# A change to a kernel

A Trainium2 kernel in Tile for eight cores. Each change is traced through the code before it is run; then its result is given, and at the end why.

## The inputs

From the reference program:

~~~python
kernel_name = 'mk_cond_resid_d1_seqx_r4_d7d879'
_drawn_inputs = setup_float32
def setup_float32(seed: int=0):
    np.random.seed(seed)
    _w = jnp.asarray
    def _rec_inputs():
        import jax
        import jax.numpy as jnp
        _rk = jax.random.key(0)
        x = -0.0005207 + 1.001 * jax.random.normal(jax.random.fold_in(_rk, 1), (16, 256, 256), jnp.float32)
        _lenS = 256 - jax.random.randint(jax.random.fold_in(_rk, 7), (16,), 0, max(1, 256 // 4) + 1, jnp.int32)
        _lenS2 = 256 - jax.random.randint(jax.random.fold_in(_rk, 8), (16,), 0, max(1, 256 // 4) + 1, jnp.int32)
        fside_Bx8_0 = jax.random.uniform(jax.random.fold_in(_rk, 11), (16, 8), jnp.float32, 0.0, 0.556406)
        condB_sharedgateprob = jax.random.uniform(jax.random.fold_in(_rk, 12), (16,), jnp.float32, 0.0, 0.794948)
        return (x, fside_Bx8_0, condB_sharedgateprob)
    x, fside_Bx8_0, condB_sharedgateprob = _rec_inputs()
    def _L0_cond_setup():
        import jax, jax.numpy as jnp
        import numpy as np
        E, B, S, D, F = (8, 2, 256, 256, 1024)
        key = jax.random.key(0)
        ks = jax.random.split(key, 9)
        sc_d = 1.0 / np.sqrt(D)
        sc_f = 1.0 / np.sqrt(F)
        hidden_states = jax.random.normal(ks[0], (B, S, D), dtype=jnp.float32)
        gating_probs = jax.nn.softmax(jax.random.normal(ks[1], (B, E), dtype=jnp.float32), axis=-1)
        shared_gate_prob = jax.nn.sigmoid(jax.random.normal(ks[2], (B, 1), dtype=jnp.float32))
        Wg = jax.random.normal(ks[3], (E, D, F), dtype=jnp.float32) * sc_d
        Wu = jax.random.normal(ks[4], (E, D, F), dtype=jnp.float32) * sc_d
        Wd = jax.random.normal(ks[5], (E, F, D), dtype=jnp.float32) * sc_f
        Sg = jax.random.normal(ks[6], (D, F), dtype=jnp.float32) * sc_d
        Su = jax.random.normal(ks[7], (D, F), dtype=jnp.float32) * sc_d
        Sd = jax.random.normal(ks[8], (F, D), dtype=jnp.float32) * sc_f
        return {'hidden_states': hidden_states, 'gating_probs': gating_probs, 'shared_gate_prob': shared_gate_prob, 'Wg': Wg, 'Wu': Wu, 'Wd': Wd, 'Sg': Sg, 'Su': Su, 'Sd': Sd}
    _L0_cond_all = _L0_cond_setup()
    _L0_cond_in = {k: v for k, v in _L0_cond_all.items() if k in ('Wg', 'Wu', 'Wd', 'Sg', 'Su', 'Sd')}
    del _L0_cond_all
    return {'x': x, 'fside_Bx8_0': fside_Bx8_0, 'condB_sharedgateprob': condB_sharedgateprob, 'L0_cond_Wg': _L0_cond_in['Wg'], 'L0_cond_Wu': _L0_cond_in['Wu'], 'L0_cond_Wd': _L0_cond_in['Wd'], 'L0_cond_Sg': _L0_cond_in['Sg'], 'L0_cond_Su': _L0_cond_in['Su'], 'L0_cond_Sd': _L0_cond_in['Sd']}
def setup_float32(seed=0):
    import zlib
    import numpy as np
    out = dict(_drawn_inputs(seed))
    spreads = {}
    factors = {}
    for name, (base, spread) in spreads.items():
        noise = np.random.default_rng([zlib.crc32(name.encode()), seed]).standard_normal(out[name].shape)
        drawn = base * np.exp(spread * noise) if base else spread * noise
        out[name] = jnp.asarray(drawn.astype(out[name].dtype))
    for name, factor in factors.items():
        out[name] = (out[name] * factor).astype(out[name].dtype)
    return out
def setup_inputs():
    return {k: jnp.asarray(v).astype(jnp.bfloat16) for k, v in setup_float32(0).items()}
~~~

## The kernel

This version passes the check below.

~~~python
from contextlib import ExitStack
from concourse import mybir, masks
from concourse.libnrt import PhysicalAddress, logical_to_physical_core_id
from concourse.kernels.custom_comms.operand import get_peer_info
BF = mybir.dt.bfloat16
F32 = mybir.dt.float32
ACT = mybir.ActivationFunctionType
ALU = mybir.AluOpType
ENG = mybir.EngineType
E, F, D = 9, 1024, 256
GROUPS = [list(range(8))]
QUARTERS = [slice(d, d + 64) for d in (0, 128, 64, 192)]
TAIL = 24
LEAD = 1
def input_shard_spec():
    s = ("core_a", "core_b", "hbm")
    return {"x": (s, None, None), "fside_Bx8_0": (s, None), "condB_sharedgateprob": (s,)}
def gather_to_rank0(tc, cc, pieces, waits):
    for arm in tc.SwitchCoreId([ENG.Pool, ENG.SP]):
        node = arm.pa.node_id
        base = arm.logical - arm.logical % 8
        r = arm.logical - base
        pa0 = PhysicalAddress.from_phys(logical_to_physical_core_id(base, node), node_id=node)
        if r:
            peer = get_peer_info(arm.pa, pa0)
            for sem, _, parts, _ in pieces:
                for src, dst in parts:
                    cc.remote_dma(dst(r), src, remote_sem=sem, local_sem=sem, pid=pa0.pnc,
                                  routing_id=pa0.rid, dma_engine_mask=peer.peer_dma_mask)
            for sem, _, parts, _ in pieces:
                cc.wait_inc(sem, bin(peer.peer_dma_mask).count("1") * len(parts),
                            acquire_for_writing=[src for src, _ in parts], block_collective=True)
        else:
            total = 0
            for k in range(1, 8):
                pk = PhysicalAddress.from_phys(logical_to_physical_core_id(base + k, node), node_id=node)
                total += bin(get_peer_info(pk, pa0).peer_dma_mask).count("1")
            for k, piece in enumerate(pieces):
                piece[3](True)
                if k == 0:
                    cc.wait_entry_barrier(synchronizes=[p[1] for p in pieces])
                for sem, sent in waits:
                    if sent[-1] is piece:
                        cc.wait_inc(sem, total * sum(len(p[2]) for p in sent), acquire=[p[1] for p in sent])
                        for p in sent:
                            p[3](False)
def kernel(tc, ins, outs):
    nc = tc.nc
    out = outs[0].rearrange("b s d -> (b s) d").rearrange("(r q p) d -> p r q d", r=8, p=128)
    xrows = ins["x"].rearrange("b s d -> (b s) d")
    x = ins["x"].rearrange("b s d -> (b s) d").rearrange("(q p) d -> p q d", p=128)
    Wg, Wu, Wd = ins["L0_cond_Wg"], ins["L0_cond_Wu"], ins["L0_cond_Wd"]
    Sg, Su, Sd = ins["L0_cond_Sg"], ins["L0_cond_Su"], ins["L0_cond_Sd"]
    with ExitStack() as ctx:
        const = ctx.enter_context(tc.sbuf_pool(name="const", bufs=1))
        work = ctx.enter_context(tc.sbuf_pool(name="work", bufs=5))
        keep = ctx.enter_context(tc.sbuf_pool(name="keep", bufs=1))
        pg = ctx.enter_context(tc.psum_pool(name="pg", bufs=3))
        pu = ctx.enter_context(tc.psum_pool(name="pu", bufs=3))
        pacc = ctx.enter_context(tc.psum_pool(name="pacc", bufs=2))
        xs = const.tile([128, 4, D], BF, name="xs")
        wg = [const.tile([128, 2, F], BF, name=f"wg{e}") for e in range(E)]
        wu = [const.tile([128, 2, F], BF, name=f"wu{e}") for e in range(E)]
        wd = [const.tile([128, 8, D], BF, name=f"wd{e}") for e in range(E)]
        gsrc = [(Wg[e] if e < 8 else Sg).rearrange("(c p) f -> p c f", p=128) for e in range(E)]
        usrc = [(Wu[e] if e < 8 else Su).rearrange("(c p) f -> p c f", p=128) for e in range(E)]
        dsrc = [(Wd[e] if e < 8 else Sd).rearrange("(c p) f -> p c f", p=128) for e in range(E)]
        gp = const.tile([128, 2, 8], BF, name="gp")
        sg = const.tile([128, 2], BF, name="sg")
        ident = const.tile([128, 128], BF, name="ident")
        warm = const.tile([128, 128], BF, name="warm")
        xq0 = const.tile([128, D], BF, name="xq0")
        xq1 = const.tile([128, 128], BF, name="xq1")
        every = [const.tile([128, 7, 2 - i, D], BF, name=f"every{i}") for i in range(2)]
        every_h = const.tile([64, 7, D], BF, name="every_h")
        every_q = [const.tile([32, 7, D], BF, name=f"every_q{i}") for i in range(2)]
        arrivals = (*every_q[::-1], every_h, *every[::-1])
        def load_gu(e, lo, hi):
            f = slice(lo * 128, hi * 128)
            nc.sync.dma_start(out=wg[e][:, :, f], in_=gsrc[e][:, :, f])
            nc.sync.dma_start(out=wu[e][:, :, f], in_=usrc[e][:, :, f])
        def load_d(e, lo, hi):
            nc.sync.dma_start(out=wd[e][:, lo:hi], in_=dsrc[e][:, lo:hi])
        xT = const.tile([128, 2, 2, 128], BF, name="xT")
        xT2 = const.tile([128, 2, 2, 128], BF, name="xT2")
        with tc.manual_schedule(engines={ENG.SP, ENG.Pool, ENG.Activation}):
            nc.gpsimd.dma_start(out=gp[:].rearrange("p b e -> p (b e)"),
                                in_=ins["fside_Bx8_0"].rearrange("b e -> (b e)").partition_broadcast(128))
            nc.gpsimd.dma_start(out=sg[:], in_=ins["condB_sharedgateprob"][:].partition_broadcast(128))
            masks.make_identity(nc, ident[:])
            nc.sync.dma_start(out=xs[:, 0], in_=x[:, 0])
            load_gu(0, 0, 2)
            nc.sync.dma_start_transpose(out=xT[:, 1], in_=xrows[128:256])
            nc.vector.memset(warm[:], 0.0)
            nc.vector.memset(xq0[96:128], 0.0)
            nc.scalar.activation(out=wg[0][:, 0, 256:257], in_=warm[:, 0:1], func=ACT.Silu)
            nc.scalar.dma_start(out=wg[0][:, :, 256:512], in_=gsrc[0][:, :, 256:512])
            nc.scalar.dma_start(out=wu[0][:, :, 256:512], in_=usrc[0][:, :, 256:512])
            for c in range(4, 8, 2):
                load_gu(0, c, c + 2)
                load_d(0, c - 4, c - 2)
            load_gu(1, 0, 2)
            load_d(0, 4, 6)
            load_gu(1, 2, 4)
            load_d(0, 6, 8)
            load_d(1, 0, 4)
            load_gu(1, 4, 8)
            load_d(1, 4, 8)
            for c in range(0, 8, 4):
                load_gu(2, c, c + 4)
                load_d(2, c, c + 4)
            for e in range(3, E):
                load_gu(e, 0, 8)
                for c in range(0, 8, 4):
                    load_d(e, c, c + 4)
                if e == 3:
                    for q in range(2):
                        nc.sync.dma_start_transpose(out=xT2[:, q], in_=xrows[256 + q * 128:384 + q * 128])
                    for q in range(1, 4):
                        nc.sync.dma_start(out=xs[:, q], in_=x[:, q])
                    nc.sync.dma_start(out=xq0[64:96], in_=xrows[448:480])
                    for dh in range(2):
                        nc.sync.dma_start(out=xq1[64 + dh * 32:96 + dh * 32],
                                          in_=xrows[480:512, dh * 128:(dh + 1) * 128])
        coef = const.tile([128, 2, E], F32, name="coef")
        om = const.tile([128, 2], F32, name="om")
        items = [(p, e, c0) for p in range(2) for e in range(E) for c0 in range(0, 8, 2)]
        a, b = items[:36], items[36:]
        state = {}
        def project(dst, w, it, q=None):
            p, e, c0 = it
            xt = (xT, xT2)[p]
            if it == (0, 0, 0):
                for k in range(2):
                    for j in range(2):
                        nc.tensor.matmul(dst[:, j, q * 128:(q + 1) * 128], w[:, k, j * 128:(j + 1) * 128],
                                         xt[:, q, k], start=j + k + q == 0, stop=k == 1, skip_group_check=True)
                return
            for j in range(2):
                for k in range(2):
                    nc.tensor.matmul(dst[:, j, :], w[:, k, (c0 + j) * 128:(c0 + j + 1) * 128],
                                     xt[:, :, k], start=k == 0, stop=k == 1)
        def gate_up(it):
            p, e, c0 = it
            g = pg.tile([128, 2, 256], F32, name="g")
            u = pu.tile([128, 2, 256], F32, name="u")
            if it == (0, 0, 0):
                for q in range(2):
                    project(g, wg[e], it, q)
                    project(u, wu[e], it, q)
            else:
                project(g, wg[e], it)
            s = work.tile([128, 2, 256], BF, name="s")
            nc.scalar.activation(out=s[:], in_=g[:], func=ACT.Silu)
            if it != (0, 0, 0):
                project(u, wu[e], it)
            if p:
                h = keep.tile([128, 2, 256], BF, name=f"h{e}_{c0}")
            else:
                h = work.tile([128, 2, 256], BF, name="h")
            nc.vector.scalar_tensor_tensor(out=h[:], in0=u[:], scalar=coef[:, p, e:e + 1], in1=s[:],
                                           op0=ALU.mult, op1=ALU.mult)
            state[it] = h
        def down(it, acc, q0, nq):
            p, e, c0 = it
            h = state[it]
            for j in range(2):
                for q in range(nq):
                    t = (q0 + q) % 2 * 128
                    nc.tensor.matmul(acc[:, q, :], h[:, j, t:t + 128], wd[e][:, c0 + j, :],
                                     start=e == 0 and c0 + j + q == 0, stop=e == E - 1 and c0 + j == 7,
                                     skip_group_check=True)
        def down_by_parity(it, acc, t):
            p, e, c0 = it
            h = state[it]
            for j in range(2):
                for o in range(0, 64, 32):
                    nc.tensor.matmul(acc[j * 64 + o:j * 64 + o + 32, :], h[:, j, t + o:t + o + 32], wd[e][:, c0 + j, :],
                                     start=e == 0 and c0 == 0, stop=e == E - 1 and c0 == 6, skip_group_check=True)
        def down_by_fours(pair, acc, t):
            for i, it in enumerate(pair):
                p, e, c0 = it
                h = state[it]
                for j in range(2):
                    o = i * 64 + j * 32
                    nc.tensor.matmul(acc[o:o + 32, :], h[:, j, t:t + 32], wd[e][:, c0 + j, :],
                                     start=e == 0 and c0 < 4, stop=e == E - 1 and c0 >= 4, skip_group_check=True)
        def down_last_quarter(lo, hi, late, t):
            chunks = [(it, j) for it in b for j in range(2)]
            first, rest = chunks[:-TAIL], chunks[-TAIL:]
            n = len(first) // 2 - LEAD
            work = []
            for g in range(4):
                rows = slice(g * 32, (g + 1) * 32)
                dh = slice(g % 2 * 128, (g % 2 + 1) * 128)
                side = first[:n] if g < 2 else first[n:]
                work.append([((lo, hi)[g // 2][rows, :], c, dh, i == 0, i == len(side) - 1) for i, c in enumerate(side)]
                            + [(late[g // 2][rows, :], c, QUARTERS[g], i == 0, i == TAIL - 1)
                               for i, c in enumerate(rest)])
            busy = [0] * 4
            while any(work):
                g = min((g for g in range(4) if work[g]), key=lambda g: (busy[g], g))
                dst, ((p, e, c0), j), d, start, stop = work[g].pop(0)
                nc.tensor.matmul(dst, state[p, e, c0][:, j, t:t + 32], wd[e][:, c0 + j, d], start=start, stop=stop,
                                 skip_group_check=True)
                busy[g] += d.stop - d.start
        y = const.tile([128, 3, D], BF, name="y")
        def finish(cc, acc, q0, nq):
            nc.vector.tensor_add(out=y[:, q0:q0 + nq], in0=acc[:], in1=xs[:, q0:q0 + nq])
            ev, ys = every[q0 // 2], y[:, q0:q0 + nq]
            def store(own):
                if own:
                    nc.sync.dma_start(out=out[:, 0, q0:q0 + nq], in_=ys)
                else:
                    for q in range(nq):
                        nc.sync.dma_start(out=out[:, 1:8, q0 + q], in_=ev[:, :, q])
            return cc.sems[0], ev[:].rearrange("p r q d -> p r (q d)"), [
                (ys.rearrange("p q d -> p (q d)"), lambda r: ev[:, r - 1].rearrange("p q d -> p (q d)"))], store
        def finish_first_half(cc, acc):
            part = const.tile([64, D], F32, name="part")
            yh = const.tile([64, D], BF, name="yh0")
            ev, rows = every_h, out[0:64, :, 3]
            nc.vector.tensor_add(out=part[:], in0=acc[64:128], in1=xs[0:64, 3])
            nc.vector.tensor_add(out=yh[:], in0=acc[0:64], in1=part[:])
            def store(own):
                if own:
                    nc.gpsimd.dma_start(out=rows[:, 0], in_=yh[:])
                else:
                    nc.sync.dma_start(out=rows[:, 1:8], in_=ev[:])
            return cc.sems[1], ev[:], [(yh[:], lambda r: ev[:, r - 1])], store
        def finish_third_quarter(cc, acc):
            part = const.tile([64, D], F32, name="part_q0")
            sums = [const.tile([32, D], F32, name=f"sum_q0{i}") for i in range(2)]
            yq = const.tile([32, D], BF, name="yq0")
            ev, rows = every_q[0], out[64:96, :, 3]
            nc.vector.tensor_add(out=part[:], in0=acc[64:128], in1=xq0[64:128])
            for i in range(2):
                o = slice(i * 32, (i + 1) * 32)
                nc.vector.tensor_add(out=sums[i][:], in0=acc[o], in1=part[o])
            nc.vector.tensor_add(out=yq[:], in0=sums[0][:], in1=sums[1][:])
            def store(own):
                if own:
                    nc.gpsimd.dma_start(out=rows[:, 0], in_=yq[:])
                else:
                    nc.sync.dma_start(out=rows[:, 1:8], in_=ev[:])
            return cc.sems[2], ev[:], [(yq[:], lambda r: ev[:, r - 1])], store
        def fold_last_quarter(lo, hi):
            part = const.tile([64, 128], F32, name="part_q1")
            early = const.tile([128, 64], F32, name="early_q1")
            for c in range(0, 128, 64):
                nc.vector.tensor_add(out=part[:, c:c + 64], in0=hi[64:128, c:c + 64], in1=xq1[64:128, c:c + 64])
            for i in range(2):
                d = slice(i * 64, (i + 1) * 64)
                nc.vector.tensor_add(out=early[d], in0=lo[0:64, d], in1=part[:, d])
            return early
        def finish_last_quarter(cc, late, early):
            yq = const.tile([128, 64], BF, name="yq1")
            ev, rows = every_q[1], out[96:128, :, 3]
            for i in range(2):
                rs = slice(i * 64, (i + 1) * 64)
                nc.vector.tensor_add(out=yq[rs], in0=late[i][rs], in1=early[rs])
            parts = [(yq[k * 32:(k + 1) * 32], d) for k, d in enumerate(QUARTERS)]
            own = const.tile([32, D], BF, name="own_q1")
            for src, d in parts:
                nc.vector.tensor_copy(out=own[:, d], in_=src)
            def store(mine):
                if mine:
                    nc.gpsimd.dma_start(out=rows[:, 0], in_=own[:])
                else:
                    nc.sync.dma_start(out=rows[:, 1:8], in_=ev[:])
            return cc.sems[3], ev[:], [(src, lambda r, d=d: ev[:, r - 1, d]) for src, d in parts], store
        with tc.manual_schedule(engines={ENG.PE, ENG.DVE, ENG.Activation}):
            dummy = pu.tile([128, 512], F32, name="dummy", tag="u")
            def warmup(n):
                for _ in range(n):
                    nc.tensor.matmul(dummy[:, 0:128], warm[:], warm[:], start=True, stop=True)
            warmup(17)
            for c in range(2):
                pt = pg.tile([128, 128], BF, name=f"pt{c}", tag="g")
                nc.tensor.transpose(pt[:], xs[:, 0, c * 128:(c + 1) * 128], ident[:])
                nc.vector.tensor_copy(out=xT[:, 0, c], in_=pt[:])
            warmup(3)
            nc.vector.tensor_scalar(out=om[:], in0=sg[:], scalar1=-1.0, scalar2=1.0, op0=ALU.mult, op1=ALU.add)
            for blk in range(2):
                nc.vector.tensor_scalar(out=coef[:, blk, 0:8], in0=gp[:, blk, :], scalar1=om[:, blk:blk + 1],
                                        scalar2=None, op0=ALU.mult)
            nc.vector.tensor_copy(out=coef[:, :, 8], in_=sg[:])
            acc0 = pacc.tile([128, 2, D], F32, name="acc0", tag="acc")
            acc1 = pacc.tile([128, 1, D], F32, name="acc1", tag="acc")
            late = b[-7:]
            for i, it in enumerate(items):
                gate_up(it)
                if it == (0, 7, 0):
                    for t in arrivals:
                        head = t[0:1].rearrange("p r q d -> p (r q d)") if len(t.shape) == 4 else \
                            t[0:1].rearrange("p r d -> p (r d)")
                        nc.gpsimd.tensor_copy(out=head[:, 0:1], in_=state[it][0:1, 0, 0:1])
                    cc = ctx.enter_context(tc.collective(replica_groups=GROUPS, sems=4,
                                                         shared_outs=[t[:] for t in arrivals]))
                if i > 1 and items[i - 2] not in late:
                    prev = items[i - 2]
                    if prev[0]:
                        down(prev, acc1, 2, 1)
                    else:
                        down(prev, acc0, 0, 2)
                    if prev == a[-1]:
                        first = finish(cc, acc0, 0, 2)
                        gather_to_rank0(tc, cc, [first], [])
            for it in late:
                down(it, acc1, 2, 1)
            second = finish(cc, acc1, 2, 1)
            gather_to_rank0(tc, cc, [second], [(cc.sems[0], [first, second])])
            nc.tensor.addr_align(256, offset=204)
            acc = pacc.tile([128, D], F32, name="acc_h0", tag="acc")
            for it in b:
                down_by_parity(it, acc, 128)
            piece = finish_first_half(cc, acc)
            gather_to_rank0(tc, cc, [piece], [(piece[0], [piece])])
            acc = pacc.tile([128, D], F32, name="acc_q0", tag="acc")
            for i in range(0, 36, 2):
                down_by_fours(b[i:i + 2], acc, 192)
            third = finish_third_quarter(cc, acc)
            lo, hi = [pg.tile([128, 128], F32, name=f"acc_q1{n}", tag="g") for n in ("lo", "hi")]
            late = [pu.tile([128, 64], F32, name=f"acc_q1{n}", tag="u") for n in range(2)]
            down_last_quarter(lo, hi, late, 224)
            early = fold_last_quarter(lo, hi)
            last = finish_last_quarter(cc, late, early)
            nc.sync.clobber_nop(outs=[nc.sync.lower_ap(every[0][:])])
            gather_to_rank0(tc, cc, [third, last], [(p[0], [p]) for p in (third, last)])
~~~

## The check

Each version is built for the chip and then run in the instruction-level simulator with its race detector on. The run must end, and the outputs must be finite and agree with the reference within bounds. A version can fail by a data race, a semaphore race, a deadlock, NaN or inf, wrong values, a read of memory that it has not written, or a refusal by the build. The simulator fills memory that was never written with NaN and refuses most reads of bytes that still belong to an earlier tile. Tile gives a tile its slot at its first write; tiles of one tag take their slots in the order in which the code first writes them, while other ready work may be reordered; a deadlock over slots is found when the kernel is built.

## Change 1, to the kernel above

~~~diff
--- before.py
+++ after.py
@@ -10,6 +10,8 @@
 E, F, D = 9, 1024, 256
 GROUPS = [list(range(8))]
 QUARTERS = [slice(d, d + 64) for d in (0, 128, 64, 192)]
+LAG = (5, 6)
+TOKENS = (256, 192, 64)
 TAIL = 24
 LEAD = 1
 def input_shard_spec():
@@ -46,7 +48,7 @@
                             p[3](False)
 def kernel(tc, ins, outs):
     nc = tc.nc
-    out = outs[0].rearrange("b s d -> (b s) d").rearrange("(r q p) d -> p r q d", r=8, p=128)
+    out = outs[0].rearrange("b s d -> (b s) d").rearrange("(r n) d -> n r d", r=8)
     xrows = ins["x"].rearrange("b s d -> (b s) d")
     x = ins["x"].rearrange("b s d -> (b s) d").rearrange("(q p) d -> p q d", p=128)
     Wg, Wu, Wd = ins["L0_cond_Wg"], ins["L0_cond_Wu"], ins["L0_cond_Wd"]
@@ -54,11 +56,12 @@
     with ExitStack() as ctx:
         const = ctx.enter_context(tc.sbuf_pool(name="const", bufs=1))
         work = ctx.enter_context(tc.sbuf_pool(name="work", bufs=5))
+        pairs = ctx.enter_context(tc.sbuf_pool(name="pairs", bufs=3))
         keep = ctx.enter_context(tc.sbuf_pool(name="keep", bufs=1))
         pg = ctx.enter_context(tc.psum_pool(name="pg", bufs=3))
         pu = ctx.enter_context(tc.psum_pool(name="pu", bufs=3))
         pacc = ctx.enter_context(tc.psum_pool(name="pacc", bufs=2))
-        xs = const.tile([128, 4, D], BF, name="xs")
+        xs = const.tile([128, 2, D], BF, name="xs")
         wg = [const.tile([128, 2, F], BF, name=f"wg{e}") for e in range(E)]
         wu = [const.tile([128, 2, F], BF, name=f"wu{e}") for e in range(E)]
         wd = [const.tile([128, 8, D], BF, name=f"wd{e}") for e in range(E)]
@@ -71,10 +74,9 @@
         warm = const.tile([128, 128], BF, name="warm")
         xq0 = const.tile([128, D], BF, name="xq0")
         xq1 = const.tile([128, 128], BF, name="xq1")
-        every = [const.tile([128, 7, 2 - i, D], BF, name=f"every{i}") for i in range(2)]
-        every_h = const.tile([64, 7, D], BF, name="every_h")
+        every = [const.tile([TOKENS[p] // 2, 7, 2, D], BF, name=f"every{p}") for p in range(2)]
         every_q = [const.tile([32, 7, D], BF, name=f"every_q{i}") for i in range(2)]
-        arrivals = (*every_q[::-1], every_h, *every[::-1])
+        arrivals = (*every_q[::-1], *every[::-1])
         def load_gu(e, lo, hi):
             f = slice(lo * 128, hi * 128)
             nc.sync.dma_start(out=wg[e][:, :, f], in_=gsrc[e][:, :, f])
@@ -82,7 +84,7 @@
         def load_d(e, lo, hi):
             nc.sync.dma_start(out=wd[e][:, lo:hi], in_=dsrc[e][:, lo:hi])
         xT = const.tile([128, 2, 2, 128], BF, name="xT")
-        xT2 = const.tile([128, 2, 2, 128], BF, name="xT2")
+        xT2 = const.tile([128, 2, 256], BF, name="xT2")
         with tc.manual_schedule(engines={ENG.SP, ENG.Pool, ENG.Activation}):
             nc.gpsimd.dma_start(out=gp[:].rearrange("p b e -> p (b e)"),
                                 in_=ins["fside_Bx8_0"].rearrange("b e -> (b e)").partition_broadcast(128))
@@ -96,27 +98,28 @@
             nc.scalar.activation(out=wg[0][:, 0, 256:257], in_=warm[:, 0:1], func=ACT.Silu)
             nc.scalar.dma_start(out=wg[0][:, :, 256:512], in_=gsrc[0][:, :, 256:512])
             nc.scalar.dma_start(out=wu[0][:, :, 256:512], in_=usrc[0][:, :, 256:512])
-            for c in range(4, 8, 2):
-                load_gu(0, c, c + 2)
-                load_d(0, c - 4, c - 2)
+            load_gu(0, 4, 6)
+            load_gu(0, 6, 8)
             load_gu(1, 0, 2)
-            load_d(0, 4, 6)
+            load_d(0, 0, 4)
             load_gu(1, 2, 4)
-            load_d(0, 6, 8)
-            load_d(1, 0, 4)
-            load_gu(1, 4, 8)
-            load_d(1, 4, 8)
-            for c in range(0, 8, 4):
-                load_gu(2, c, c + 4)
-                load_d(2, c, c + 4)
-            for e in range(3, E):
-                load_gu(e, 0, 8)
+            load_gu(1, 4, 6)
+            load_d(0, 4, 8)
+            load_gu(1, 6, 8)
+            for e in range(2, 4):
                 for c in range(0, 8, 4):
-                    load_d(e, c, c + 4)
-                if e == 3:
+                    load_gu(e, c, c + 4)
+                    load_d(e - 1, c, c + 4)
+            for e in range(4, E + 1):
+                if e < E:
+                    load_gu(e, 0, 8)
+                for c in range(0, 8, 4 if e < 8 else 8):
+                    load_d(e - 1, c, c + (4 if e < 8 else 8))
+                if e == 6:
                     for q in range(2):
-                        nc.sync.dma_start_transpose(out=xT2[:, q], in_=xrows[256 + q * 128:384 + q * 128])
-                    for q in range(1, 4):
+                        nc.sync.dma_start_transpose(out=xT2[:, :, q * 128:q * 128 + 128],
+                                                    in_=xrows[256 + q * 128:384 + q * 128])
+                    for q in range(1, 2):
                         nc.sync.dma_start(out=xs[:, q], in_=x[:, q])
                     nc.sync.dma_start(out=xq0[64:96], in_=xrows[448:480])
                     for dh in range(2):
@@ -124,59 +127,115 @@
                                           in_=xrows[480:512, dh * 128:(dh + 1) * 128])
         coef = const.tile([128, 2, E], F32, name="coef")
         om = const.tile([128, 2], F32, name="om")
+        hsum, wsum, hpair = {}, {}, {}
+        h2 = keep.tile([128, 8 * E, TOKENS[2]], BF, name="h2")
+        sm = const.tile([128, 7, 128], F32, name="sm")
+        r = [const.tile([128, 128], F32, name=f"r{i}") for i in range(4)]
+        def sum_weights(w, v):
+            nc.vector.tensor_add(out=w[:, :, 0:2], in0=v[:, :, :, 0:128], in1=v[:, :, :, 128:256])
+            nc.vector.tensor_sub(out=w[:, :, 2:4].rearrange("p i a d -> p i (a d)"), in0=v[:, :, 0], in1=v[:, :, 1])
+            nc.vector.tensor_add(out=w[:, :, 4], in0=v[:, :, 0, 0:128], in1=v[:, :, 1, 128:256])
+        def sum_weights_half(n):
+            w = pairs.tile([128, 2, 5, 128], BF, name="wsum", bufs=5)
+            e, c = divmod(n % 18 * 4, 8)
+            sum_weights(w, wd[e][:, c:c + 4].rearrange("p (i j) d -> p i j d", j=2))
+            wsum[n] = w
+        def sum_hidden_half(n):
+            t = pairs.tile([128, 2, 5, 128], BF, name="hsum", bufs=5)
+            h, m = hpair[n], TOKENS[n // 18] // 2
+            nc.vector.tensor_add(out=t[:, :, 0:2, 0:m], in0=h[:, :, 0].rearrange("p i (a d) -> p i a d", a=2),
+                                 in1=h[:, :, 1].rearrange("p i (a d) -> p i a d", a=2))
+            nc.vector.tensor_sub(out=t[:, :, 2:4, 0:m], in0=h[:, :, :, m:2 * m], in1=h[:, :, :, 0:m])
+            nc.vector.tensor_add(out=t[:, :, 4, 0:m], in0=h[:, :, 0, 0:m], in1=h[:, :, 1, m:2 * m])
+            hsum[n] = t
+        def down_products(p, k):
+            n, i = divmod(p * 36 + k, 2)
+            e, c = divmod(k * 2, 8)
+            m = TOKENS[p] // 2
+            h, t, w = hpair[n][:, i], hsum[n][:, i, :, 0:m], wsum[n][:, i]
+            ha, hb = h[:, 0, 0:m], h[:, 1, m:2 * m]
+            ba, bb = wd[e][:, c, 0:128], wd[e][:, c + 1, 128:256]
+            if k == 0:
+                m_acc[p] = [pacc.tile([128, 4, 128], F32, name=f"m{p}{i}", tag="acc") for i in range(2)]
+            for m1, (a, b) in enumerate(((t[:, 4], w[:, 4]), (hb, w[:, 2]), (t[:, 0], bb), (t[:, 3], w[:, 1]),
+                                         (t[:, 1], ba), (ha, w[:, 3]), (t[:, 2], w[:, 0]))):
+                dst = m_acc[p][m1 // 4][:, m1 % 4]
+                if p:
+                    dst, a, b = dst[:, 0:m], b, a
+                nc.tensor.matmul(dst, a, b, start=k == 0 and m1 % 4 == 0, stop=k == 35, skip_group_check=True)
+        m_acc = {}
+        def take_products(p):
+            for i in range(2):
+                n = 4 - i
+                nc.scalar.copy(out=sm[:, 4 * i:4 * i + n], in_=m_acc[p][i][:, 0:n])
+        def combine_products(p, xb, yb):
+            m = 128 if p == 0 else TOKENS[p] // 2
+            m1, n4, m5, n7, m2, m3, m6 = [sm[:, i, 0:m] for i in range(7)]
+            c11, c12, c21, c22 = [t[:, 0:m] for t in r]
+            add, sub = nc.vector.tensor_add, nc.vector.tensor_sub
+            yield lambda: sub(out=c11, in0=m1, in1=n4)
+            yield lambda: sub(out=c21, in0=m2, in1=n4)
+            yield lambda: add(out=c12, in0=m3, in1=m5)
+            yield lambda: sub(out=c22, in0=m1, in1=m2)
+            yield lambda: sub(out=c11, in0=c11, in1=m5)
+            yield lambda: add(out=c22, in0=c22, in1=m3)
+            yield lambda: add(out=yb(1, 0), in0=c21, in1=xb(1, 0))
+            yield lambda: add(out=yb(0, 1), in0=c12, in1=xb(0, 1))
+            yield lambda: sub(out=c11, in0=c11, in1=n7)
+            yield lambda: add(out=c22, in0=c22, in1=m6)
+            yield lambda: add(out=yb(0, 0), in0=c11, in1=xb(0, 0))
+            yield lambda: add(out=yb(1, 1), in0=c22, in1=xb(1, 1))
         items = [(p, e, c0) for p in range(2) for e in range(E) for c0 in range(0, 8, 2)]
-        a, b = items[:36], items[36:]
+        items += [(2, e, c0) for e in range(E) for c0 in range(0, 8, 4)]
+        b = [(2, e, c0) for e in range(E) for c0 in range(0, 8, 2)]
         state = {}
         def project(dst, w, it, q=None):
             p, e, c0 = it
-            xt = (xT, xT2)[p]
+            xt = (lambda k: xT[:, :, k], lambda k: xT2[:, k, 0:192], lambda k: xT2[:, k, 192:256])[p]
             if it == (0, 0, 0):
                 for k in range(2):
                     for j in range(2):
                         nc.tensor.matmul(dst[:, j, q * 128:(q + 1) * 128], w[:, k, j * 128:(j + 1) * 128],
-                                         xt[:, q, k], start=j + k + q == 0, stop=k == 1, skip_group_check=True)
+                                         xT[:, q, k], start=j + k + q == 0, stop=k == 1, skip_group_check=True)
                 return
-            for j in range(2):
+            for j in range(dst.shape[1]):
                 for k in range(2):
                     nc.tensor.matmul(dst[:, j, :], w[:, k, (c0 + j) * 128:(c0 + j + 1) * 128],
-                                     xt[:, :, k], start=k == 0, stop=k == 1)
+                                     xt(k), start=k == 0, stop=k == 1)
         def gate_up(it):
             p, e, c0 = it
-            g = pg.tile([128, 2, 256], F32, name="g")
-            u = pu.tile([128, 2, 256], F32, name="u")
+            n = TOKENS[p]
+            g = pg.tile([128, 2, 256], F32, name="g")[:].rearrange("p j t -> p (j t)")
+            u = pu.tile([128, 2, 256], F32, name="u")[:].rearrange("p j t -> p (j t)")
+            s = work.tile([128, 2, 256], BF, name="s")[:].rearrange("p j t -> p (j t)")
+            v = work.tile([128, 2, 256], BF, name="v")[:].rearrange("p j t -> p (j t)")
+            g, u, s, v = [t[:, 0:(4 if p == 2 else 2) * n].rearrange("p (j t) -> p j t", t=n) for t in (g, u, s, v)]
             if it == (0, 0, 0):
                 for q in range(2):
                     project(g, wg[e], it, q)
                     project(u, wu[e], it, q)
             else:
                 project(g, wg[e], it)
-            s = work.tile([128, 2, 256], BF, name="s")
-            nc.scalar.activation(out=s[:], in_=g[:], func=ACT.Silu)
+            nc.scalar.activation(out=s, in_=g, func=ACT.Silu)
             if it != (0, 0, 0):
                 project(u, wu[e], it)
-            if p:
-                h = keep.tile([128, 2, 256], BF, name=f"h{e}_{c0}")
+            if p == 2:
+                h = h2[:, e * 8 + c0:e * 8 + c0 + 4]
+                nc.vector.scalar_tensor_tensor(out=h, in0=u, scalar=coef[:, 1, e:e + 1], in1=s,
+                                               op0=ALU.mult, op1=ALU.mult)
+                for c in range(0, 4, 2):
+                    state[p, e, c0 + c] = h[:, c:c + 2]
             else:
-                h = work.tile([128, 2, 256], BF, name="h")
-            nc.vector.scalar_tensor_tensor(out=h[:], in0=u[:], scalar=coef[:, p, e:e + 1], in1=s[:],
-                                           op0=ALU.mult, op1=ALU.mult)
-            state[it] = h
-        def down(it, acc, q0, nq):
-            p, e, c0 = it
-            h = state[it]
-            for j in range(2):
-                for q in range(nq):
-                    t = (q0 + q) % 2 * 128
-                    nc.tensor.matmul(acc[:, q, :], h[:, j, t:t + 128], wd[e][:, c0 + j, :],
-                                     start=e == 0 and c0 + j + q == 0, stop=e == E - 1 and c0 + j == 7,
-                                     skip_group_check=True)
-        def down_by_parity(it, acc, t):
-            p, e, c0 = it
-            h = state[it]
-            for j in range(2):
-                for o in range(0, 64, 32):
-                    nc.tensor.matmul(acc[j * 64 + o:j * 64 + o + 32, :], h[:, j, t + o:t + o + 32], wd[e][:, c0 + j, :],
-                                     start=e == 0 and c0 == 0, stop=e == E - 1 and c0 == 6, skip_group_check=True)
+                k, i = divmod(p * 36 + c0 // 2 + e * 4, 2)
+                if i == 0:
+                    hpair[k] = pairs.tile([128, 2, 2, 256], BF, name="hpair", bufs=5)[:, :, :, 0:n]
+                h = hpair[k][:, i]
+                nc.scalar.activation(out=v, in_=u, func=ACT.Copy, scale=coef[:, p, e:e + 1])
+                nc.vector.tensor_mul(out=h, in0=s, in1=v)
+                if i:
+                    sum_hidden_half(k)
+                    sum_weights_half(k)
+                state[it] = h
         def down_by_fours(pair, acc, t):
             for i, it in enumerate(pair):
                 p, e, c0 = it
@@ -204,35 +263,25 @@
                 nc.tensor.matmul(dst, state[p, e, c0][:, j, t:t + 32], wd[e][:, c0 + j, d], start=start, stop=stop,
                                  skip_group_check=True)
                 busy[g] += d.stop - d.start
-        y = const.tile([128, 3, D], BF, name="y")
-        def finish(cc, acc, q0, nq):
-            nc.vector.tensor_add(out=y[:, q0:q0 + nq], in0=acc[:], in1=xs[:, q0:q0 + nq])
-            ev, ys = every[q0 // 2], y[:, q0:q0 + nq]
+        y = const.tile([128, 2, D], BF, name="y")
+        yT = const.tile([128, 2, TOKENS[1]], BF, name="yT")
+        y1 = const.tile([TOKENS[1] // 2, 2, D], BF, name="y1")
+        def finish(cc, p, ys):
+            ev, h, t0 = every[p], TOKENS[p] // 2, p * 256
             def store(own):
-                if own:
-                    nc.sync.dma_start(out=out[:, 0, q0:q0 + nq], in_=ys)
-                else:
-                    for q in range(nq):
-                        nc.sync.dma_start(out=out[:, 1:8, q0 + q], in_=ev[:, :, q])
+                for q in range(2):
+                    rows = out[t0 + q * h:t0 + (q + 1) * h]
+                    if own:
+                        nc.sync.dma_start(out=rows[:, 0], in_=ys[:, q])
+                    else:
+                        nc.sync.dma_start(out=rows[:, 1:8], in_=ev[:, :, q])
             return cc.sems[0], ev[:].rearrange("p r q d -> p r (q d)"), [
                 (ys.rearrange("p q d -> p (q d)"), lambda r: ev[:, r - 1].rearrange("p q d -> p (q d)"))], store
-        def finish_first_half(cc, acc):
-            part = const.tile([64, D], F32, name="part")
-            yh = const.tile([64, D], BF, name="yh0")
-            ev, rows = every_h, out[0:64, :, 3]
-            nc.vector.tensor_add(out=part[:], in0=acc[64:128], in1=xs[0:64, 3])
-            nc.vector.tensor_add(out=yh[:], in0=acc[0:64], in1=part[:])
-            def store(own):
-                if own:
-                    nc.gpsimd.dma_start(out=rows[:, 0], in_=yh[:])
-                else:
-                    nc.sync.dma_start(out=rows[:, 1:8], in_=ev[:])
-            return cc.sems[1], ev[:], [(yh[:], lambda r: ev[:, r - 1])], store
         def finish_third_quarter(cc, acc):
             part = const.tile([64, D], F32, name="part_q0")
             sums = [const.tile([32, D], F32, name=f"sum_q0{i}") for i in range(2)]
             yq = const.tile([32, D], BF, name="yq0")
-            ev, rows = every_q[0], out[64:96, :, 3]
+            ev, rows = every_q[0], out[448:480]
             nc.vector.tensor_add(out=part[:], in0=acc[64:128], in1=xq0[64:128])
             for i in range(2):
                 o = slice(i * 32, (i + 1) * 32)
@@ -243,7 +292,7 @@
                     nc.gpsimd.dma_start(out=rows[:, 0], in_=yq[:])
                 else:
                     nc.sync.dma_start(out=rows[:, 1:8], in_=ev[:])
-            return cc.sems[2], ev[:], [(yq[:], lambda r: ev[:, r - 1])], store
+            return cc.sems[1], ev[:], [(yq[:], lambda r: ev[:, r - 1])], store
         def fold_last_quarter(lo, hi):
             part = const.tile([64, 128], F32, name="part_q1")
             early = const.tile([128, 64], F32, name="early_q1")
@@ -255,7 +304,7 @@
             return early
         def finish_last_quarter(cc, late, early):
             yq = const.tile([128, 64], BF, name="yq1")
-            ev, rows = every_q[1], out[96:128, :, 3]
+            ev, rows = every_q[1], out[480:512]
             for i in range(2):
                 rs = slice(i * 64, (i + 1) * 64)
                 nc.vector.tensor_add(out=yq[rs], in0=late[i][rs], in1=early[rs])
@@ -268,7 +317,7 @@
                     nc.gpsimd.dma_start(out=rows[:, 0], in_=own[:])
                 else:
                     nc.sync.dma_start(out=rows[:, 1:8], in_=ev[:])
-            return cc.sems[3], ev[:], [(src, lambda r, d=d: ev[:, r - 1, d]) for src, d in parts], store
+            return cc.sems[2], ev[:], [(src, lambda r, d=d: ev[:, r - 1, d]) for src, d in parts], store
         with tc.manual_schedule(engines={ENG.PE, ENG.DVE, ENG.Activation}):
             dummy = pu.tile([128, 512], F32, name="dummy", tag="u")
             def warmup(n):
@@ -285,44 +334,50 @@
                 nc.vector.tensor_scalar(out=coef[:, blk, 0:8], in0=gp[:, blk, :], scalar1=om[:, blk:blk + 1],
                                         scalar2=None, op0=ALU.mult)
             nc.vector.tensor_copy(out=coef[:, :, 8], in_=sg[:])
-            acc0 = pacc.tile([128, 2, D], F32, name="acc0", tag="acc")
-            acc1 = pacc.tile([128, 1, D], F32, name="acc1", tag="acc")
-            late = b[-7:]
+            combine = [combine_products(0, lambda t, d: xs[:, t, d * 128:(d + 1) * 128],
+                                        lambda t, d: y[:, t, d * 128:(d + 1) * 128]),
+                       combine_products(1, lambda t, d: xT2[:, d, t * 96:(t + 1) * 96],
+                                        lambda t, d: yT[:, d, t * 96:(t + 1) * 96])]
             for i, it in enumerate(items):
                 gate_up(it)
                 if it == (0, 7, 0):
                     for t in arrivals:
                         head = t[0:1].rearrange("p r q d -> p (r q d)") if len(t.shape) == 4 else \
                             t[0:1].rearrange("p r d -> p (r d)")
-                        nc.gpsimd.tensor_copy(out=head[:, 0:1], in_=state[it][0:1, 0, 0:1])
-                    cc = ctx.enter_context(tc.collective(replica_groups=GROUPS, sems=4,
+                        nc.gpsimd.tensor_copy(out=head[:, 0:1], in_=state[0, 7, 0][0:1, 0, 0:1])
+                    cc = ctx.enter_context(tc.collective(replica_groups=GROUPS, sems=3,
                                                          shared_outs=[t[:] for t in arrivals]))
-                if i > 1 and items[i - 2] not in late:
-                    prev = items[i - 2]
-                    if prev[0]:
-                        down(prev, acc1, 2, 1)
-                    else:
-                        down(prev, acc0, 0, 2)
-                    if prev == a[-1]:
-                        first = finish(cc, acc0, 0, 2)
-                        gather_to_rank0(tc, cc, [first], [])
-            for it in late:
-                down(it, acc1, 2, 1)
-            second = finish(cc, acc1, 2, 1)
-            gather_to_rank0(tc, cc, [second], [(cc.sems[0], [first, second])])
-            nc.tensor.addr_align(256, offset=204)
-            acc = pacc.tile([128, D], F32, name="acc_h0", tag="acc")
-            for it in b:
-                down_by_parity(it, acc, 128)
-            piece = finish_first_half(cc, acc)
-            gather_to_rank0(tc, cc, [piece], [(piece[0], [piece])])
+                for p in range(2):
+                    k = i - LAG[p] - 36 * p
+                    if 0 <= k < 36:
+                        down_products(p, k)
+                    if k == 35:
+                        take_products(p)
+                    if k > 35:
+                        for _ in range(3):
+                            for step in combine[p]:
+                                step()
+                                break
+                if i == 46:
+                    first = finish(cc, 0, y[:])
+                    gather_to_rank0(tc, cc, [first], [])
+                if i == 60:
+                    nc.tensor.addr_align(256, offset=33)
+                if i == 87:
+                    pt = pg.tile([TOKENS[1] // 2, 2, D], BF, name="y1t", tag="g")
+                    for t in range(2):
+                        for d in range(2):
+                            nc.tensor.transpose(pt[:, t, d * 128:(d + 1) * 128], yT[:, d, t * 96:(t + 1) * 96], ident[:])
+                    nc.scalar.copy(out=y1[:], in_=pt[:])
+                    second = finish(cc, 1, y1[:])
+                    gather_to_rank0(tc, cc, [second], [(cc.sems[0], [first, second])])
             acc = pacc.tile([128, D], F32, name="acc_q0", tag="acc")
             for i in range(0, 36, 2):
-                down_by_fours(b[i:i + 2], acc, 192)
+                down_by_fours(b[i:i + 2], acc, 0)
             third = finish_third_quarter(cc, acc)
             lo, hi = [pg.tile([128, 128], F32, name=f"acc_q1{n}", tag="g") for n in ("lo", "hi")]
             late = [pu.tile([128, 64], F32, name=f"acc_q1{n}", tag="u") for n in range(2)]
-            down_last_quarter(lo, hi, late, 224)
+            down_last_quarter(lo, hi, late, 32)
             early = fold_last_quarter(lo, hi)
             last = finish_last_quarter(cc, late, early)
             nc.sync.clobber_nop(outs=[nc.sync.lower_ap(every[0][:])])
~~~

### Trace

1. Hunks in order.
 - `LAG` and `TOKENS` are new.
 - `out` is re-viewed as `n r d`.
 - A pool `pairs` is added, and `xs` shrinks to two blocks.
 - `every` becomes [128,7,2,256] and [96,7,2,256], and `every_h` goes.
 - `xT2` becomes [128,2,256].
 - The weight DMAs on SP are reordered.
 - `down` and `down_by_parity` give way to seven products per chunk pair. They use `hsum`, `wsum`, `hpair`, two `acc` banks per pass, `sm` and `r`.
 - `items` becomes 36+36+18, with hidden values of pass 2 in `h2`.
 - `finish` is rewritten, `finish_first_half` goes, and the semaphore indices shift to 0..2.
 - The main loop gains the lags, the combine steps, an `addr_align` at i=60 and a transpose at i=87.

2. SBUF space, in bytes per partition.
 - Weights 110592, `xs` 1024, small inputs 1316: 112932.
 - Arrivals 14336+7168: 134436. `xT` and `xT2` 2048, `coef` and `om` 80: 136564.
 - `h2` 72·64·2=9216: 145780. `sm` 3584 and `r` 2048: 151412.
 - `y`, `yT`, `y1` 2816: 154228. Tail tiles 4992: 159220.
 - `work` 10·1024: 169460. `pairs` 5·(2560+2560+2048)=35840: 205300.
 The Trainium skill's SBUF page gives about 208 KiB usable, so about 7,500 bytes remain. PSUM is 3+3+2=8 banks, with every tile at most 2 KiB. Both fit.

3. Is the product algebra right? With A11=`ha` and A22=`hb`, the hidden sums are t0=A11+A12, t1=A21+A22, t2=A21−A11, t3=A22−A12, t4=A11+A22. The weight sums are w0=B11+B12, w1=B21+B22, w2=B11−B21, w3=B12−B22, w4=B11+B22. The seven products in order are M1, −M4, M5, −M7, M2, M3, M6, which matches `m1, n4, m5, n7, m2, m3, m6`. C11=m1−n4−m5−n7, C21=m2−n4, C12=m3+m5 and C22=m1−m2+m3+m6 are the four block results of that scheme.

4. Do several groups in one bank lose sums? `m_acc[p][i]` is [128,4,128] F32, exactly one bank. `start=k == 0 and m1 % 4 == 0` sets the flag once per bank, on the first matmul issued there. The other regions' first matmuls then find clear bits and overwrite disjoint columns. This is the first idiom that the skill's PSUM page allows, and every output covers 128 partitions: tokens in pass 0, and d in pass 1 after `dst, a, b = dst[:, 0:m], b, a`. No sum is lost.

5. Lags and slots. In pass 0, k=i−5, so k=0 falls at i=5, k=20 at i=25 and k=35 at i=40. In pass 1, k=i−42, so i=42..77. `hpair` n is first written at i=2n. In pass 0 the iteration before has issued k=2n−6, the first use of pair n−3, so pairs n−3..n are live, four of five slots. In pass 1 k lags one more, so k=2n−7 is the last one issued and again four are live. `hsum` and `wsum` appear at i=2n+1, and pair n's first product k=2n is at i=2n+5 or later. No slot cycle appears. `acc` holds two pass 0 tiles, then two pass 1 tiles from i=42, after the copies at i=40. `acc_q0` comes after the copies at i=77.

6. Are the combine steps complete before use? Three steps run at each of i=41..44, twelve in all, before `finish` at 46. Pass 1 runs at i=78..81, before the transposes at 87. `items` has 90 entries, so 87 is reached.

7. Which bytes does each accumulator read touch? `take_products` says `nc.scalar.copy(out=sm[:, 4 * i:4 * i + n], in_=m_acc[p][i][:, 0:n])`. Its slice bounds the product index, while the last dimension stays full at 128 columns.
 - Pass 0, i=40: `m = TOKENS[0] // 2` is 128. Each matmul has 128 d columns, so regions 0..3 of bank 0 and 0..2 of bank 1 are wholly written. The unused region 3 of bank 1 is skipped by n=3.
 - Pass 1, i=77: m is 96. All seven matmuls write `dst[:, 0:m]`, columns 0..95 of each region, for every k from 0 to 35. The copy still reads 0..127.

8. Does any other instruction write columns 96..127 of the pass 1 tiles? The tiles come from `pacc.tile([128, 4, 128], ..., tag="acc")` at k==0 of pass 1 and have no memset. `start` clears bits and leaves data alone, as the PSUM page says. The only writers are those matmuls. The two `acc` slots belonged to the pass 0 tiles `m00` and `m01`, whose data fills those columns. So the first copy at i=77 reads 32 columns in each of four regions whose bytes still belong to the earlier tile. That `combine_products` later takes only `sm[:, i, 0:m]` with m=96 does not help, because the read has already been made. This is a fault on every schedule.

9. Remaining slices for 96 tokens: `hsum` is read through `[:, i, :, 0:m]`, `hpair` is cut to `0:n`, and `xT2` and `yT` are cut by 96. The hidden-sum write also stops at m, so only `take_products` lacks the cut.

10. Pass 2 project: `dst.shape[1]` is 4, c0 is 0 or 4, and the chunks reach 7. `h2` rows e·8+c0..+3 are set, and `state` gets both chunk pairs. `down_by_fours(..., 0)` and `down_last_quarter(..., 32)` read tokens 0..31 and 32..63, that is rows 448..511, matching `out[448:480]` and `out[480:512]`.

11. Operands. ACT reads `u` in PSUM with a [128,1] F32 scale, which the ScalarE page permits. `tensor_mul` has both inputs in SBUF starting at partition 0. The `y1t` transposes take [128,96] bf16 to [96,128] bf16 at even, contiguous columns, so each element lands at its own address. ACT then reads `pt` whole, and the four transposes wrote all 96×2×256 of it.

12. Communication: `sems=3` serves indices 0, 1 and 2. `every_h` and its wait go together. `sems[0]` still counts first and second in one wait. Rows for p=1 are 256..351 and 352..447.

13. Weighing: steps 2 to 6 and 9 to 12 close on the printed lines. Step 8 does not, since it depends on no timing. The values would be finite and discarded, so wrong numbers are not the symptom. The expected first failure is the refusal of the ACT copy in `take_products(1)` at i=77, for reading bytes of an earlier tile.

Verdict before the run: it reads memory that it has not written, or goes out of bounds (chance of passing: 6 in 100).

### Result

The version read memory that it had not written, or went out of bounds.

~~~text
concourse.bass_interp.WorkerFailure: Worker process crashed during simulation: 1 (exit code 1), 2 (exit code 1), 3 (exit code 1), 4 (exit code 1), 5 (exit code 1), 6 (exit code 1), 7 (exit code 1), 8 (exit code 1)
Worker 1 raised RuntimeError: Attempt to read data for psum tensor m10_1381 (id: 92) accessed memory that's potentially conflicting with
- m00_394 (line 159, id: 16)
(The other workers' errors are in this exception's `raised`, and on stderr.)
~~~

## Trying a fix

Steps 7 and 8 found this fault. The message's m10_1381 is the first pass 1 tile of `m_acc`, and m00_394 is the pass 0 tile that held its slot. `take_products(1)` copies 128 columns per region where the matmuls wrote 96, so the copy needs the bound `TOKENS[p] // 2`.

~~~diff
--- before.py
+++ after.py
@@ -168,5 +168,6 @@
             for i in range(2):
                 n = 4 - i
-                nc.scalar.copy(out=sm[:, 4 * i:4 * i + n], in_=m_acc[p][i][:, 0:n])
+                m = TOKENS[p] // 2
+                nc.scalar.copy(out=sm[:, 4 * i:4 * i + n, 0:m], in_=m_acc[p][i][:, 0:n, 0:m])
         def combine_products(p, xb, yb):
             m = 128 if p == 0 else TOKENS[p] // 2
~~~

Pass 0 keeps its full 128 columns, and pass 1 reads exactly columns 0 to 95, which the k=0 to 35 matmuls wrote and which `combine_products` consumes. No tile, count or semaphore changes. The remaining risk is a later fault that the refusal hid: the transposes and `second` at i=87, the tail's slices of `h2`, or the bounds on the values after the bf16 sums. Those lines trace cleanly, so a pass is more likely than not. Chance of passing: 80 in 100.

The patched version passed the check.

The run confirms that bounding both sides of the copy by `TOKENS[p] // 2` removes the refused read, and that no later fault shows under this check; the patched version was not run on a chip. The patch cures the fault: the program itself no longer reads the unwritten columns. It adds no wait and gives up no overlap and no part of the change. The printed code shows no second place to mend.

## Why change 1 failed

The rule that decides the case is the check's own: most reads of bytes that still belong to an earlier tile are refused, this copy among them, whether or not the values are used later. Before the change, every tile under tag `acc` was written over exactly the columns that `finish` and its siblings read, so a slot's earlier data was never reached.

A chip would not be harmed by this read. By the Trainium skill's PSUM page `start` clears bits and leaves data, so the extra columns hold old finite sums. They land in `sm` beyond column 95, where `sm[:, i, 0:m]` never looks.

The trace in hindsight. The trace's forecast was right, and steps 7 and 8 decided it. Recounting gives the same 205300 bytes, lags i = 5 to 40 and 42 to 77, the same seven products, and 32 columns in each of four regions for the first copy. The failing run stopped at this read, before any output was compared, so it left steps 9 to 12 unproved. The patched version keeps the lines of those steps unchanged and passes, which closes their doubts under this check, not on a chip.

To carry over. When one tile shape serves passes of different widths, compare the columns that each pass's matmuls write with the columns that every PSUM read of that tile covers, including reads whose extra values are later dropped.
